# A change to a kernel

A Trainium2 kernel in raw Bass. Each change is traced through the code before it is run; then its result is given, and at the end why.

## The inputs

From the reference program:

~~~python
kernel_name = 'mk_decoder_postln_d1_seqx_r8_0bb897'
~~~

The reference program's inputs, by name, type and shape:

~~~text
x: float32 [8, 256, 128]
ctx_1024: float32 [8, 1601, 128]
L0_attn_Wq: float32 [128, 128]
L0_attn_Wk: float32 [128, 128]
L0_attn_Wv: float32 [128, 128]
L0_attn_Wp: float32 [128, 128]
L0_attn_pos_emb_k: float32 [256, 8]
L0_xattn_Wq: float32 [128, 128]
L0_xattn_Wk: float32 [128, 128]
L0_xattn_Wv: float32 [128, 128]
L0_xattn_Wo: float32 [128, 128]
L0_ffn_Wr: float32 [128, 8]
L0_ffn_W1: float32 [8, 128, 512]
L0_ffn_W2: float32 [8, 512, 128]
~~~

## The kernel

This version passes the check below. Parts that the changes do not touch are left out, as marked.

~~~python
import concourse.bass as bass
from concourse import mybir
from contextlib import ExitStack
def decoder_layer(nc, x, ctx_in, w_self, pos_emb, w_cross, w_router, w1, w2, out):
    f32, bf16, i32 = mybir.dt.float32, mybir.dt.bfloat16, mybir.dt.int32
    ALU = mybir.AluOpType
    ACT = mybir.ActivationFunctionType
    AX = mybir.AxisListType.X
    P = 128
    B, S, D = x.shape
    TK = ctx_in.shape[1]
    HD = pos_emb.shape[1]
    H = D // HD
    R = pos_emb.shape[0] // 2
    E, _, FF = w1.shape
    ST = S // P
    TT = -(-TK // P)
    LAST0 = TK - P
    OVER = (TT - 1) * P - LAST0
    TP = -(-TK // 4) * 4
    CAP = int(1.25 * B * S / E)
    SCALE = float(HD) ** -0.5
    EPS = 1e-5
    G = 4
    HG = H // G
    NP = 3
    KR = NP * NP * HD
    KM = KR + NP
    V1 = HD + 1
    LAG = 6
    SLOTS = -(-TT // 2)
    BLK = SLOTS * H
    NCH = 4
    C0 = [TK * c // NCH for c in range(NCH + 1)]
# ... lines 35 to 37 left out
    NTOK = B * ST
# ... lines 39 to 42 left out
    for s in range(16):
        for k in range(SLOTS):
# ... lines 45 to 58 left out
            if 6 <= s <= 9 and k in (3, 6):
                use(s, k, ("kp", "vp")[(s - 6) // 2], 2 * ((s - 6) % 2) + (k == 6))
# ... lines 61 to 65 left out
    assert NU % 2 == 0
    index = {(n, a): u for u, (_, _, n, a) in enumerate(uses)}
    slot_uses = {}
    for s, k, n, a in uses:
        slot_uses.setdefault((s, k), []).append((n, a))
    ctx = ExitStack()
    with ctx:
        def sb(name, shape, dt=f32):
# ... lines 74 to 82 stand in the diff
        d_rel = nc.dram_tensor("d_rel", (G, ST, P, HG * RW), f32).ap()
        d_so = nc.dram_tensor("d_so", (B, H, V1, S), f32).ap()
        d_o = nc.dram_tensor("d_o", (B, H, V1, S), f32).ap()
        d_disp = nc.dram_tensor("d_disp", (E * CAP, D), f32).ap()
        d_eout = nc.dram_tensor("d_eout", (E * CAP, D), f32).ap()
        ident = sb("ident", [P, P])
        ones_bf = sb("ones_bf", [P, P], bf16)
        upper = sb("upper", [P, P], bf16)
        vmask = sb("vmask", [P, 1])
        minus_half = sb("minus_half", [P, NTOK])
        rank = sb("rank", [P, E])
# ... lines 94 to 97 left out
        etab = bias_raw[0:HD, 13 * D:17 * D]
        etmp = bias_raw[0:HD, 17 * D:21 * D]
        epart = bias_raw[0:HD, 21 * D:27 * D].bitcast(bf16).rearrange("p (c r) -> p c r", c=NP)
        wT = sb("wT", [P, 8, D])
        WQ, WK, WV, WP, XQ, XK, XV, XO = range(8)
        wr = sb("wr", [P, E])
        posr = sb("posr", [P, 2, HD])
        estack = sb("estack", [KR, 4 * P], bf16)
# ... lines 106 to 108 left out
        sq = sb("sq", [KR, H, S], bf16)
        sk = sb("sk", [KR, H, S], bf16)
        sv = sb("sv", [P, ST, H, V1])
# ... lines 112 to 127 left out
        ctxs = sb("ctxs", [P, TT, D])
        ctxT = sb("ctxT", [P, TK])
        k32 = sb("k32", [P, TP])
        tmp32 = sb("tmp32", [P, TP])
        kp = sb("kp", [P, NP, TP], bf16)
        qkp, qp = kp[:, :, 0:2 * S], kp[:, :, 0:S]
        vst = sb("vst", [P, G, TT, HG, V1])
        ks_raw = sb("ks_raw", [P, H * TP], bf16)
        ks = ks_raw[0:KM, :].rearrange("p (h t) -> p h t", h=H)
        qs = sb("qs", [KM, H, S], bf16)
        vb = sb("vb", [P, G, TT, HG, V1])
# ... lines 139 to 142 left out
        mp = sb("mp", [HG * ST, NP, P], bf16)
# ... lines 144 to 155 left out
        pe_ = sb("pe_", [P, ST, E])
        pmx = sb("pmx", [P, ST])
        psm = sb("psm", [P, ST])
        oh = sb("oh", [P, ST, E])
        okk = sb("okk", [P, ST])
        ohb = sb("ohb", [P, ST, E], bf16)
        acc = sb("acc", [P, 2, E], bf16)
        cum = sb("cum", [P, ST, E])
# ... lines 164 to 172 left out
        NR = -(-CAP // P)
        FT = FF // P
        ks32, over = ks_raw[:].bitcast(f32), [0]
        def later(*shape):
            n, at = 1, over[0]
            for d in shape:
                n *= d
            over[0] += n
            assert over[0] <= H * TP // 2
            names = "abc"[:len(shape)]
            return ks32[:, at:at + n].rearrange(f"p ({' '.join(names)}) -> p {' '.join(names)}",
                                                **dict(zip(names, shape)))
        w1s = later(2, FF)
        w2s = later(2, FT * D).rearrange("p i (f d) -> p i f d", f=FT)
        ein = later(2, NR, D)
        einT = later(2, CAP)
        hT = later(2, FT, CAP)
        eo = later(2, NR, D)
        comb = later(NTOK, D)
        st3 = sb("st3", [P, NTOK, 6])
        mv3 = sb("mv3", [P, NTOK, 2])
        rs3 = sb("rs3", [P, NTOK])
        banks = [ctx.enter_context(nc.psum_tensor(f"bank{i}", [P, 512], f32)) for i in range(8)]
        b_sc = banks[0:2]
        b_mx = banks[2:4]
# ... lines 198 to 209 stand in the diff
        s_zero = sem("dispatch_zeroed")
        s_x = sem("x_loaded")
        s_ctx = sem("ctx_loaded")
        s_full = [sem("side_bank0_written"), sem("side_bank1_written")]
        s_read = [sem("side_bank0_read"), sem("side_bank1_read")]
        s_sqp = sem("self_parts_steps")
        s_sqd = sem("self_parts_stored")
        s_sst = sem("self_stacks_loaded")
# ... lines 218 to 231 left out
        s_qp = sem("q_parts_steps")
        s_qd = sem("q_parts_stored")
        s_kp = sem("k_parts_steps")
        s_kd = sem("k_parts_stored")
        s_ql = [sem(f"q_stack_loaded_{g}") for g in range(G)]
        s_kl = [sem(f"k_stack_loaded_{g}") for g in range(G)]
# ... lines 238 to 260 left out
        s_disp = sem("dispatch_rows_ready")
        s_x2c = sem("x2_kept")
        s_sct = sem("tokens_dispatched")
        s_ew = [sem("expert_weights_loaded_0"), sem("expert_weights_loaded_1")]
        s_et = sem("expert_rows_transposed")
        s_etc = sem("expert_rows_kept")
        s_eh = sem("expert_hidden_written")
        s_ehs = sem("expert_hidden_kept_scalar")
        s_ehv = sem("expert_hidden_kept_vector")
        s_eow = sem("expert_output_written")
        s_eo = sem("expert_output_kept")
        s_es = sem("expert_output_stored")
        s_cc = sem("combination_rows_filled")
        s_g = sem("combination_rows_gathered")
        s_cch = sem("combination_vector_steps")
        s_res = sem("result_ready")
        s_out = sem("output_stored")
        s_passed = {e: sem(f"waits_passed_{n}") for e, n in (
            (mybir.EngineType.SP, "sp"), (mybir.EngineType.Pool, "pool"), (mybir.EngineType.DVE, "dve"))}
        def wait_alone(eng, s, v):
            eng.wait_ge(s, v).then_inc(s_passed[eng.engine], 1)
        def wait(eng, s, v):
            if isinstance(v, int):
                if v > 0:
                    eng.wait_ge(s, v)
            elif eng.engine in (mybir.EngineType.SP, mybir.EngineType.Pool):
                wait_alone(eng, s, v)
            else:
                eng.wait_ge(s, v)
        class Steps:
            def __init__(self, eng, s, per, alone=False):
                self.eng, self.s, self.per, self.k, self.alone = eng, s, per, 0, alone
            def link(self, b, ins):
                self.k = self.k % self.per + 1
                ins.then_inc(self.s, 1)
                if self.alone and not isinstance(b, int):
# ... lines 297 to 318 left out
        def run(eng, maxima, attend, finish, side, maxt):
            def period(b, prev=True, cur=True, nxt=True):
                for s in range(H):
                    for k in range(SLOTS):
# ... lines 323 to 336 left out
            for s in range(H):
                for k in range(SLOTS):
                    side(0, s, k)
            period(0, prev=False)
            with eng.Fori(1, B - 1) as b:
                period(b)
            period(B - 1, nxt=False)
            period(B, cur=False, nxt=False)
# ... lines 345 to 347 left out
        NPC = 4
# ... lines 349 to 351 left out
        def _(sp):
# ... lines 353 to 355 left out
            sp.dma_start(posr[:], pos_emb.rearrange("(r p) d -> p r d", p=P)).then_inc(s_win, 16)
            wait(sp, s_ep, NPC)
            sp.dma_start(d_e.rearrange("a d r -> d a r"), epart[:]).then_inc(s_ed, 16)
            wait(sp, s_ed, 16)
            for c in range(NP):
                sp.dma_start(estack[c * NP * HD:(c + 1) * NP * HD, :],
                             d_e.rearrange("a d r -> (a d) r")).then_inc(s_est, 16)
            wait(sp, s_const, NCONST)
# ... lines 364 to 387 stand in the diff
                    sp.dma_start(xin[:], x[bass.ds(b, 1)].rearrange("o (t p) d -> p (o t) d", p=P)
                                 ).then_inc(s_x, 16)
                    for n in (2, 3):
                        wait_full(sp, b - 1, "ctxT", n)
                    sp.dma_start(ctxs[:, 0:TT - 1, :], ctx_in[bass.ds(b, 1), 0:(TT - 1) * P, :]
# ... lines 393 to 409 stand in the diff
                            for n in (2, 3):
                                wait_read(sp, b, "qe", g * 8 + st * HG + n)
                            wait(sp, s_bias[g % 2][st], 16 * (2 * (b - 1) + g // 2 + 1))
                            sp.dma_start(d_rel[g, st], qe[:, st]).then_inc(s_rel[g % 2][st], 16)
                    if (s, k) == ((3, 1), (4, 1), (6, 1), (8, 1))[g]:
                        wait(sp, s_z, ST * (H * b + HG * (g - 1)))
                        for st in range(ST):
                            wait(sp, s_rel[g % 2][st], 16 * (2 * b + g // 2 + 1))
                            sp.dma_start(bias[:, g % 2, st],
                                         bass.AP(tensor=d_rel.tensor, offset=(g * ST + st) * P * HG * RW + P,
# ... lines 420 to 428 left out
                if k == SLOTS - 1:
# ... lines 430 to 436 left out
            def store(b, raw, scratch, p, done):
                sp.dma_start(scratch[bass.ds(b, 1), 2 * p:2 * p + 2].rearrange("o h e s -> e (o h) s"),
                             raw[:, p % 2]).then_inc(done[p % 2], 16)
            def spread(b, num, den, scratch, stored, done):
                for i in range(2):
                    wait(sp, stored[i], 16 * H // 4 * (b + 1))
                sp.dma_start(num[:], scratch[bass.ds(b, 1), :, 0:HD].rearrange("o h d s -> (o h) d s")
                             ).then_inc(done, 16)
                sp.dma_start(den[:], scratch[bass.ds(b, 1), :, HD].rearrange("o h s -> (o h) s").unsqueeze(1)
                             .to_broadcast([H, HD, S])).then_inc(done, 16)
# ... lines 447 to 450 left out
            def maxima(b, s, k):
                if (s, k) == (1, SLOTS - 1):
                    stacks(b, 2)
                if (s, k) == (5, SLOTS - 1):
                    stacks(b, 3)
                if k == 4 and s in (HG, 2 * HG, 3 * HG):
                    rows(b, s // HG - 1)
            def finish(b, s, k):
                if (s, k) == (0, 4):
                    rows(b, G - 1)
# ... lines 461 to 465 left out
            def rows(b, g):
                wait(sp, s_md, 16 * (G * b + g + 1))
                sp.dma_start(qs[KR:KM, g * HG:(g + 1) * HG, :].rearrange("r h s -> r (h s)"),
                             d_m[bass.ds(b, 1), :, g * HG:(g + 1) * HG]
                             .rearrange("o c h t s -> (o c) (h t s)")).then_inc(s_ml[g], 16)
            run(sp, maxima, attend, finish, side, nothing)
            wait(sp, s_pv, B * BLK)
            def experts(e2):
                for i in range(2):
                    e = e2 * 2 + i
                    wait(sp, s_eow, e)
                    sp.dma_start(w1s[:, i, :], w1[bass.ds(e, 1)].rearrange("o d f -> (o d) f")
                                 ).then_inc(s_ew[i], 16)
                    sp.dma_start(w2s[:, i], w2[bass.ds(e, 1)].rearrange("o (t p) d -> p (o t) d", p=P)
                                 ).then_inc(s_ew[i], 16)
                    wait(sp, s_sct, 16 * NTOK)
                    for r in range(NR):
# ... lines 483 to 493 stand in the diff
            for j in range(0, NTOK, 4):
                wait(sp, s_res, j // 4 + 1)
                sp.dma_start(out.rearrange("b (t p) d -> p (b t) d", p=P)[:, j:j + 4, :],
                             comb[:, j:j + 4, :]).then_inc(s_out, 16)
            wait(sp, s_out, 16 * NTOK // 4)
        @block.gpsimd
        def _(pool):
            nc.gpsimd.memset(ident[:], 0.0).then_inc(s_const, 1)
            nc.gpsimd.memset(upper[:], 1.0).then_inc(s_const, 1)
            nc.gpsimd.memset(vmask[:], 1.0).then_inc(s_const, 1)
            nc.gpsimd.memset(zeros[:], 0.0).then_inc(s_const, 1)
            nc.gpsimd.iota(rank[:], pattern=[[-1, E]], base=E, channel_multiplier=0,
# ... lines 506 to 511 left out
            nc.gpsimd.affine_select(out=vmask[:], in_=vmask[:], compare_op=ALU.is_ge, fill=0.0, base=-OVER,
                                    pattern=[[0, 1]], channel_multiplier=1).then_inc(s_const, 1)
            nc.gpsimd.memset(minus_half[:], -0.5)
            nc.gpsimd.memset(ones_bf[:], 1.0).then_inc(s_const, 1)
            def deviation(n, mv, rs, step, done):
                nc.gpsimd.tensor_scalar(rs, mv, EPS, None, ALU.add).then_inc(step, 1)
                wait(pool, step, n + 1)
                nc.gpsimd.tensor_tensor(rs, rs, minus_half[:, 0:rs.shape[1]], ALU.pow).then_inc(done, 1)
            def split(b, src, tmp, part, steps):
                steps.link(b, nc.gpsimd.tensor_copy(part(0), src))
                steps.link(b, nc.gpsimd.tensor_tensor(tmp, src, part(0), ALU.subtract))
# ... lines 523 to 551 stand in the diff
                if (s, k) == (13, 5):
# ... lines 553 to 562 stand in the diff
                wait(pool, s_m32, G * b + g + 1)
                wait(pool, s_md, 16 * (G * b + g))
                split(G * b + g, m32[:], mt[:], lambda a: mp[:, a, :], m_steps)
                pool.dma_start(d_m[bass.ds(b, 1), :, g * HG:(g + 1) * HG].rearrange("o c h t s -> (h t) (o c) s"),
                               mp[:]).then_inc(s_md, 16)
            def finish(b, s, k):
                if (s, k) == (7, 6):
                    wait(pool, s_mv2, b + 1)
                    deviation(b, mv2[:, :, 1], rs2[:], s_rch[1], s_rs2)
                if (s, k) == (10, 4):
                    wait(pool, s_disp, b + 1)
                    wait(pool, s_zero, 16 * (E * CAP // (5 * P)))
                    for st in range(ST):
                        nc.gpsimd.indirect_dma_start(
                            out=d_disp, out_offset=bass.IndirectOffsetOnAxis(ap=slot_i[:, st:st + 1], axis=0),
                            in_=x2[:, st, :], in_offset=None, bounds_check=E * CAP - 1,
                            oob_is_err=False).then_inc(s_sct, 16)
                    nc.gpsimd.tensor_copy(xall[:, bass.ds(b * ST, ST), :], x2[:])
                    nc.gpsimd.tensor_copy(slots[:, bass.ds(b * ST, ST)], slot_i[:])
                    nc.gpsimd.tensor_copy(fac[:, bass.ds(b * ST, ST)], fac1[:]).then_inc(s_x2c, 1)
                    wait(pool, s_sct, 16 * ST * (b + 1))
            run(pool, nothing, nothing, finish, side, maxt)
            wait(pool, s_x2c, B)
            wait(pool, s_pv, B * BLK)
# ... lines 587 to 592 stand in the diff
                    out=comb[:, j, :], out_offset=None, in_=d_eout,
                    in_offset=bass.IndirectOffsetOnAxis(ap=slots[:, j:j + 1], axis=0),
                    bounds_check=E * CAP - 1, oob_is_err=False).then_inc(s_g, 16)
            wait(pool, s_g, 16 * NTOK)
            for n in range(NTOK // 4):
                wait(pool, s_mv3, n + 1)
                deviation(n, mv3[:, 4 * n:4 * n + 4, 1], rs3[:, 4 * n:4 * n + 4], s_rch[2], s_rs3)
        @block.scalar
        def _(act):
# ... lines 602 to 608 left out
            def side(b, s, k):
                for name, arg in slot_uses.get((s, k), ()):
                    if name == "xT":
                        keep(b, name, arg, xT[:], S)
                    if name == "qk":
                        wait(act, s_qp, NPC * b)
                        keep(b, name, arg, qk32[:], 2 * S)
                    if name == "ctxT":
# ... lines 617 to 619 left out
                        else:
                            nc.scalar.copy(ctxT[:, (TT - 1) * P:TK], bank[:, OVER:P]).then_inc(read, 1)
                    if name == "kp":
                        keep(b, name, arg, k32[:, C0[arg]:C0[arg + 1]], C0[arg + 1] - C0[arg])
# ... lines 624 to 628 left out
                    if name == "x1T":
                        keep(b, name, arg, x1T[:], S)
                    if name == "cq":
                        keep(b, name, arg, q32, S)
                if 4 <= s <= 11 and k in (3, 4):
                    h = 2 * (s - 4) + k - 3
                    act.wait_ge(s_nb, H * b + h + 1)
                    for st in range(ST):
# ... lines 637 to 642 stand in the diff
                wait(act, s_pv, n - 1)
# ... lines 644 to 651 stand in the diff
                    wait(act, s_od[h // 2 % 2], 16 * (H // 4 * b + h // 4))
                nc.scalar.copy(oraw[:, h // 2 % 2, h % 2, :],
                               b_o[h % 2 * 32:h % 2 * 32 + V1, 0:S]).then_inc(s_oc, 1)
            def maxt(b, g):
                act.wait_ge(s_mT, G * b + g + 1)
                wait(act, s_mp, NPC * (G * b + g))
                nc.scalar.copy(m32[:], b_fin[0:HG * ST, 0:P]).then_inc(s_m32, 1)
            def finish(b, s, k):
                if (s, k) == (6, 0):
                    keep_head(b, H - 1)
# ... lines 662 to 668 left out
            def experts(e2):
                for i in range(2):
                    e = e2 * 2 + i
                    act.wait_ge(s_et, e + 1)
                    nc.scalar.copy(einT[:, i, :], banks[0][:, 0:CAP]).then_inc(s_etc, 1)
                    for f in range(0, FT, 2):
                        act.wait_ge(s_eh, e * FT + f + 1)
                        nc.scalar.activation(hT[:, i, f, :], banks[1 + f][:, 0:CAP], ACT.Relu).then_inc(s_ehs, 1)
            experts(0)
            with act.Fori(1, E // 2) as e2:
                experts(e2)
        @block.vector
# ... lines 681 to 703 stand in the diff
                steps.link(b, last)
                for t in tiles:
                    last = nc.vector.bn_aggr(mv[:, t, :], stats[:, t, :])
                last.then_inc(done, 1)
            def normalize(y, mv, rs, dst, tiles):
                for t in tiles:
                    last = nc.vector.tensor_scalar(dst[:, t, :], y[:, t, :], mv[:, t, 0:1], rs[:, t:t + 1],
                                                   ALU.subtract, ALU.mult)
                return last
            def side(b, s, k):
                if (s, k) == (12, 5):
                    dve.wait_ge(s_son, 32 * (b + 1))
                    dch.link(b, nc.vector.reciprocal(soden[:], soden[:]))
                    nc.vector.tensor_tensor(soT[:], sonum[:], soden[:], ALU.mult).then_inc(s_so, 1)
                for name, arg in slot_uses.get((s, k), ()):
                    if name == "v":
                        bank, read = wait_full(dve, b, name, arg)
                        nc.vector.tensor_copy(sv[:, :, :, 0:HD],
                                              bank[:, 0:ST * D].rearrange("p (t h d) -> p t h d", t=ST, h=H)
                                              ).then_inc(read, 1)
                    if name == "vp":
                        wait(dve, s_vl[G - 1], 16 * b)
                        bank, read = wait_full(dve, b, name, arg)
                        for t in range(4 * arg, min(4 * arg + 4, TT)):
                            src = bank[:, (t % 4) * D:(t % 4 + 1) * D].rearrange("p (g h d) -> p g h d", g=G, h=HG)
                            if t < TT - 1:
                                last = nc.vector.tensor_copy(vst[:, :, t, :, 0:HD], src)
                            else:
                                last = nc.vector.tensor_scalar(vst[:, :, t, :, 0:HD], src, vmask[:, 0:1], None,
                                                               ALU.mult)
                        last.then_inc(read, 1)
                    if name == "sc":
# ... lines 736 to 748 left out
                        nc.vector.tensor_scalar(snb[:, h, :], smx[:, h, :], -SCALE, None, ALU.mult).then_inc(s_nb, 1)
# ... lines 750 to 769 left out
            def maxima(b, h, k):
                for i in ((k,) if k < SLOTS - 1 else (k, k + 1)):
# ... lines 772 to 775 left out
                if k == SLOTS - 1 and h % HG == HG - 1:
# ... lines 777 to 780 left out
            def finish(b, s, k):
                if (s, k) == (7, 1):
                    dve.wait_ge(s_on, 32 * (b + 1))
                    fch.link(b, nc.vector.reciprocal(oden[:], oden[:]))
                    nc.vector.tensor_tensor(oT[:], onum[:], oden[:], ALU.mult).then_inc(s_or, 1)
                if (s, k) == (7, 5):
                    dve.wait_ge(s_fw, NF * b + 1)
                    dve.wait_ge(s_x1c, b + 1)
                    nc.vector.tensor_tensor(y2[:], b_fin[:, 0:ST * D].rearrange("p (t d) -> p t d", t=ST),
                                            xall[:, bass.ds(b * ST, ST), :], ALU.add).then_inc(s_fr, 1)
# ... lines 791 to 795 left out
                if (s, k) == (9, 0):
                    dve.wait_ge(s_fw, NF * b + 3)
                    logits = b_fin[:, 0:ST * E].rearrange("p (t e) -> p t e", t=ST)
                    fch.link(b, nc.vector.tensor_reduce(lmx[:], logits, AX, ALU.max))
                    nc.vector.tensor_tensor(pe_[:], logits, lmx[:].unsqueeze(2).to_broadcast([P, ST, E]),
                                            ALU.subtract).then_inc(s_fr, 1)
                if (s, k) == (9, 3):
# ... lines 803 to 805 left out
                    fch.link(b, nc.vector.tensor_tensor(oh[:], pe_[:], pmx[:].unsqueeze(2).to_broadcast([P, ST, E]),
                                                        ALU.is_equal))
                    fch.link(b, nc.vector.tensor_tensor(oh[:], oh[:],
                                                        rank[:].unsqueeze(1).to_broadcast([P, ST, E]), ALU.mult))
                    nc.vector.reciprocal(psm[:], psm[:])
                    fch.link(b, nc.vector.tensor_reduce(okk[:], oh[:], AX, ALU.max))
                    nc.vector.tensor_tensor(fac1[:], pmx[:], psm[:], ALU.mult)
                    nc.vector.tensor_tensor(ohb[:], oh[:], okk[:].unsqueeze(2).to_broadcast([P, ST, E]),
                                            ALU.is_equal).then_inc(s_oh, 1)
                if (s, k) == (10, 2):
                    dve.wait_ge(s_fw, NF * b + 4)
                    nc.vector.tensor_tensor(cum[:], b_fin[:, 0:ST * E].rearrange("p (t e) -> p t e", t=ST), ohb[:],
                                            ALU.mult).then_inc(s_fr, 1)
                    dve.wait_ge(s_fr, NF * b + 4)
                    nc.vector.tensor_reduce(pos[:], cum[:], AX, ALU.add)
                    fch.link(b, nc.vector.tensor_tensor(acc[:, 0], acc[:, 0], ohb[:, 0, :], ALU.add))
                    nc.vector.tensor_scalar(kept[:], pos[:], float(CAP), None, ALU.is_le)
                    nc.vector.tensor_scalar(base[:], okk[:], -float(CAP), float(E * CAP - 1), ALU.mult, ALU.add)
                    fch.link(b, nc.vector.tensor_tensor(acc[:, 0], acc[:, 0], ohb[:, 1, :], ALU.add))
                    nc.vector.tensor_tensor(base[:], base[:], pos[:], ALU.add)
                    fch.link(b, nc.vector.tensor_scalar(koff[:], kept[:], -OOB, OOB, ALU.mult, ALU.add))
                    nc.vector.tensor_scalar(fac1[:], fac1[:], -1.0, None, ALU.add)
                    fch.link(b, nc.vector.tensor_tensor(slot_i[:], base[:], koff[:], ALU.add))
                    fch.link(b, nc.vector.tensor_tensor(fac1[:], fac1[:], kept[:], ALU.mult))
                    nc.vector.tensor_scalar(fac1[:], fac1[:], 1.0, None, ALU.add).then_inc(s_disp, 1)
            run(dve, maxima, nothing, finish, side, nothing)
            def experts(e2):
                for i in range(2):
                    e = e2 * 2 + i
                    for f in range(1, FT, 2):
                        dve.wait_ge(s_eh, e * FT + f + 1)
                        nc.vector.tensor_scalar(hT[:, i, f, :], banks[1 + f][:, 0:CAP], 0.0, None,
                                                ALU.max).then_inc(s_ehv, 1)
                    dve.wait_ge(s_eow, e + 1)
                    full = CAP // P
                    nc.vector.tensor_copy(eo[:, i, 0:full, :],
                                          banks[5 + i][:, 0:full * D].rearrange("p (t d) -> p t d", t=full)
                                          ).then_inc(s_eo, 1)
                    n = CAP - full * P
                    nc.vector.tensor_copy(eo[0:n, i, full, :], banks[5 + i][0:n, full * D:(full + 1) * D]
                                          ).then_inc(s_eo, 1)
            experts(0)
            with dve.Fori(1, E // 2) as e2:
                experts(e2)
            cch = Steps(dve, s_cch, 2)
            for n in range(NTOK // 4):
                tiles = range(4 * n, 4 * n + 4)
                dve.wait_ge(s_g, 16 * NTOK)
                for t in tiles:
                    last = nc.vector.scalar_tensor_tensor(comb[:, t, :], comb[:, t, :], fac[:, t:t + 1],
                                                          xall[:, t, :], ALU.mult, ALU.add)
# ... lines 857 to 862 left out
        def _(pe):
            pe.wait_ge(s_const, NCONST)
            pe.wait_ge(s_win, 16 * 10)
            for w in range(8):
                last = nc.tensor.transpose(banks[w // 4][:, (w % 4) * D:(w % 4 + 1) * D], wraw[:, w, :], ident[:])
                if w % 4 == 3:
                    last.then_inc(s_wt, 1)
            for r in range(2):
# ... lines 871 to 877 stand in the diff
                if name == "xT":
                    pe.wait_ge(s_x, 16 * (b + 1))
                if name == "ctxT" and arg == 0:
                    pe.wait_ge(s_ctx, 32 * (b + 1))
                if name == "qk":
                    wait_read(pe, b, "xT")
                if name == "kp" and arg == 0:
                    for n in (2, 3):
                        wait_read(pe, b, "ctxT", n)
                if name == "qe" and arg == 0:
                    pe.wait_ge(s_sst, 16 * (1 + NP) * (b + 1))
                    pe.wait_ge(s_est, 16 * NP)
# ... lines 890 to 912 left out
                if name == "ctxT":
                    for t in range(4 * arg, min(4 * arg + 4, TT)):
                        last = nc.tensor.transpose(bank[:, (t % 4) * P:(t % 4 + 1) * P], ctxs[:, t, :], ident[:])
                if name == "kp":
                    last = mm(bank[:, 0:C0[arg + 1] - C0[arg]], wT[:, XK, :], ctxT[:, C0[arg]:C0[arg + 1]])
                if name == "vp":
                    for t in range(4 * arg, min(4 * arg + 4, TT)):
                        t0 = t * P if t < TT - 1 else LAST0
                        last = mm(bank[:, (t % 4) * D:(t % 4 + 1) * D], ctxT[:, t0:t0 + P], wT[:, XV, :])
                if name == "qe":
                    g, st, n = arg // 8, arg % 8 // HG, arg % HG
                    e0 = (ST - 1 - st) * P
                    last = mm(bank[:, 0:RW], sq[:, g * HG + n, st * P:(st + 1) * P], estack[:, e0:e0 + RW])
                if name == "sc":
                    for st in range(ST):
                        last = mm(bank[:, st * S:(st + 1) * S], sq[:, arg, st * P:(st + 1) * P], sk[:, arg, :])
# ... lines 929 to 933 left out
                if name == "pv":
                    for n in range(2):
                        for jt in range(ST):
                            last = mm(bank[0:V1, n * S:(n + 1) * S], sv[:, jt, 2 * arg + n, :],
# ... lines 938 to 941 left out
                if name == "x1T":
                    for st in range(ST):
                        last = nc.tensor.transpose(bank[:, st * P:(st + 1) * P], x1[:, st, :], ident[:])
                if name == "cq":
                    last = mm(bank[:, 0:S], wT[:, XQ, :], x1T[:])
                last.then_inc(full, 1)
            def side(b, s, k):
# ... lines 949 to 958 stand in the diff
                    mm(b_mx[i % 2][:, 0:C0[c + 1] - C0[c]], qs[0:KR, h, st * P:(st + 1) * P],
                       ks[0:KR, h, C0[c]:C0[c + 1]]).then_inc(s_l1, 1)
            def maxt(b, g):
                pe.wait_ge(s_nm, G * b + g + 1)
                wait(pe, s_m32, G * b + g)
                if g in (1, 2):
                    wait(pe, s_fr, NF * (b - 1) + (1 if g == 1 else NF))
# ... lines 966 to 968 left out
            def scores(b, h, k):
                n = b * BLK + h * SLOTS + k
                i, g = h * SLOTS + k, h // HG
# ... lines 972 to 974 left out
                for t in range(2 * k, min(2 * k + 2, TT)):
                    t0 = t * P if t < TT - 1 else LAST0
                    last = mm(b_sc[i % 2][:, (t % 2) * S:(t % 2 + 1) * S], ks[:, h, t0:t0 + P], qs[:, h, :])
                last.then_inc(s_l2, 1)
            def attend(b, h, k):
                n = b * BLK + h * SLOTS + k
                i, g = h * SLOTS + k, h // HG
                if isinstance(b, int) and (b, h, k) == (0, 0, 0):
                    scores(b, h, k)
                if k < SLOTS - 1:
                    scores(b, h, k + 1)
                elif h < H - 1:
                    scores(b, h + 1, 0)
                elif not (isinstance(b, int) and b == B - 1):
# ... lines 989 to 994 left out
                for t in range(2 * k, min(2 * k + 2, TT)):
                    last = mm(b_o[h % 2 * 32:h % 2 * 32 + V1, 0:S], vb[:, g, t, h % HG, :],
                              pr[:, i % 2, (t % 2) * S:(t % 2 + 1) * S], start=t == 0, stop=t == TT - 1, shared=True)
                last.then_inc(s_pv, 1)
            def finish(b, s, k):
                def bank_free(j, maxima_done):
                    if j:
                        wait(pe, s_fr, NF * b + j)
                    if maxima_done is not None:
# ... lines 1004 to 1016 left out
                if (s, k) == (8, 6):
                    bank_free(2, None)
                    for st in range(ST):
                        last = mm(b_fin[:, st * E:(st + 1) * E], x2T[:, st * P:(st + 1) * P], wr[:])
                    last.then_inc(s_fw, 1)
                if (s, k) == (10, 1):
                    pe.wait_ge(s_oh, b + 1)
                    bank_free(3, None)
                    mm(b_fin[:, 0:E], upper[:], ohb[:, 0, :], stop=False)
                    mm(b_fin[:, 0:E], ones_bf[:], acc[:, 0], start=False)
                    mm(b_fin[:, E:2 * E], upper[:], ohb[:, 1, :], stop=False)
                    mm(b_fin[:, E:2 * E], ones_bf[:], ohb[:, 0, :], start=False, stop=False)
                    mm(b_fin[:, E:2 * E], ones_bf[:], acc[:, 0], start=False).then_inc(s_fw, 1)
            def last_maxt(b, n):
                if isinstance(b, int) and b == B - 1:
                    return G * B
                return G * (b + 1) + n
            run(pe, maxima, attend, finish, side, maxt)
            def experts(e2):
                for i in range(2):
                    e = e2 * 2 + i
                    pe.wait_ge(s_ew[i], 16 * (2 + NR) * (e2 + 1))
                    wait(pe, s_etc, e)
                    for r in range(NR):
                        n = min(P, CAP - r * P)
                        last = nc.tensor.transpose(banks[0][:, r * P:r * P + n], ein[0:n, i, r, :], ident[0:n, 0:n])
                    last.then_inc(s_et, 1)
                    pe.wait_ge(s_etc, e + 1)
                    wait(pe, s_ehs, e * (FT // 2))
                    wait(pe, s_ehv, e * (FT // 2))
                    for f in range(FT):
                        mm(banks[1 + f][:, 0:CAP], w1s[:, i, f * P:(f + 1) * P], einT[:, i, :]).then_inc(s_eh, 1)
                    pe.wait_ge(s_ehs, (e + 1) * (FT // 2))
                    pe.wait_ge(s_ehv, (e + 1) * (FT // 2))
                    wait(pe, s_eo, 2 * e)
                    for r in range(NR):
                        n = min(P, CAP - r * P)
                        for f in range(FT):
                            last = mm(banks[5 + i][0:n, r * D:(r + 1) * D], hT[:, i, f, r * P:r * P + n],
                                      w2s[:, i, f, :], start=f == 0, stop=f == FT - 1)
                    last.then_inc(s_eow, 1)
            experts(0)
            with pe.Fori(1, E // 2) as e2:
                experts(e2)
_INS = ['x', 'ctx_1024', 'L0_attn_Wq', 'L0_attn_Wk', 'L0_attn_Wv', 'L0_attn_Wp', 'L0_attn_pos_emb_k',
        'L0_xattn_Wq', 'L0_xattn_Wk', 'L0_xattn_Wv', 'L0_xattn_Wo', 'L0_ffn_Wr', 'L0_ffn_W1', 'L0_ffn_W2']
def kernel(**inputs):
# ... lines 1064 to 1069 left out
    for name in _INS:
        a = _np.ascontiguousarray(inputs[name])
        arrays[f"in_{name}_dram"] = a
        ap[name] = nc.dram_tensor(f"in_{name}_dram", a.shape, _mybir.dt.from_np(a.dtype), kind="ExternalInput").ap()
    out = nc.dram_tensor("out_0_dram", inputs["x"].shape, _mybir.dt.float32, kind="ExternalOutput").ap()
# ... lines 1075 to 1080 left out
~~~

## The check

Each version is built for the chip and then run in the instruction-level simulator with its race detector on. The run must end, and the outputs must be finite and agree with the reference within bounds. A version can fail by a data race, a semaphore race, a deadlock, NaN or inf, wrong values, a read of memory that it has not written, or a refusal by the build. The simulator fills memory that was never written with NaN and refuses most reads of bytes that still belong to an earlier tile.

## Change 1, to the kernel above

~~~diff
--- before.py
+++ after.py
@@ -74,9 +74,9 @@
             return ctx.enter_context(nc.sbuf_tensor(name, shape, dt))
         def sem(name):
             return ctx.enter_context(nc.semaphore(name))
-        d_sq = nc.dram_tensor("d_sq", (B, NP, NP, HD, H, S), bf16).ap()
+        d_sq = nc.dram_tensor("d_sq", (B, NP, HD, H, S), bf16).ap()
         d_sk = nc.dram_tensor("d_sk", (B, NP, HD, H, S), bf16).ap()
-        d_q = nc.dram_tensor("d_q", (B, NP, NP, HD, H, S), bf16).ap()
+        d_q = nc.dram_tensor("d_q", (B, NP, HD, H, S), bf16).ap()
         d_k = nc.dram_tensor("d_k", (B, NP, HD, H, TP), bf16).ap()
         d_m = nc.dram_tensor("d_m", (B, NP, H, ST, P), bf16).ap()
         d_e = nc.dram_tensor("d_e", (NP, HD, 4 * P), bf16).ap()
@@ -198,12 +198,14 @@
         b_o = banks[4]
         b_side = banks[5:7]
         b_fin = banks[7]
+        NET = 4
         NCONST = 9
         s_win = sem("weights_loaded")
         s_const = sem("constants_made")
         s_wt = sem("weights_transposed")
         s_wtc = sem("weight_transposes_kept")
         s_etab = sem("position_table_steps")
+        s_ones = sem("ones_made")
         s_ep = sem("position_parts_steps")
         s_ed = sem("position_parts_stored")
         s_est = sem("position_stack_loaded")
@@ -364,24 +366,34 @@
             for c in range(E * CAP // (5 * P)):
                 sp.dma_start(d_disp[c * 5 * P:(c + 1) * 5 * P].rearrange("(p a) d -> p (a d)", p=P),
                              zeros[:]).then_inc(s_zero, 16)
+            def store_part(b, scratch, part, c, steps, done):
+                if steps is not None:
+                    wait(sp, steps, NPC * b + (1, 3, 4)[c])
+                sp.dma_start(scratch[bass.ds(b, 1), c].rearrange("o d h s -> h (o d) s"), part).then_inc(done, 16)
+            def load_by_first(b, rows, scratch, done):
+                for c in range(NP):
+                    sp.dma_start(rows[c * NP * HD:(c + 1) * NP * HD].rearrange("r h s -> r (h s)"),
+                                 scratch[bass.ds(b, 1), c].rearrange("o d h s -> (o d) (h s)").unsqueeze(0)
+                                 .to_broadcast([NP, HD, rows.shape[1] * rows.shape[2]])).then_inc(done, 16)
+            def load_by_second(b, rows, scratch, done):
+                sp.dma_start(rows.rearrange("r h s -> r (h s)"),
+                             scratch[bass.ds(b, 1)].rearrange("o a d h s -> (o a d) (h s)").unsqueeze(0)
+                             .to_broadcast([NP, NP * HD, rows.shape[1] * rows.shape[2]])).then_inc(done, 16)
             def stacks(b, g, q=True, kv=True):
                 wait(sp, s_pv, (b - 1) * BLK + (g + 1) * HG * SLOTS)
                 if kv:
+                    wait(sp, s_ones, 2)
                     wait(sp, s_kd, 16 * NP * (b + 1))
-                    for c in range(NP):
-                        sp.dma_start(ks[c * NP * HD:(c + 1) * NP * HD, g * HG:(g + 1) * HG, :]
-                                     .rearrange("r h t -> r (h t)"),
-                                     d_k[bass.ds(b, 1), :, :, g * HG:(g + 1) * HG, :]
-                                     .rearrange("o a d h t -> (o a d) (h t)")).then_inc(s_kl[g], 16)
+                    load_by_second(b, ks[0:KR, g * HG:(g + 1) * HG, :], d_k[:, :, :, g * HG:(g + 1) * HG, :],
+                                   s_kl[g])
                     for n in (2, 3):
                         wait_read(sp, b, "vp", n)
                     sp.dma_start(vb[:, g].rearrange("p t h e -> p (t h e)"),
                                  vst[:, g].rearrange("p t h e -> p (t h e)")).then_inc(s_vl[g], 16)
                 if q:
-                    wait(sp, s_qd, 16 * NP * NP * (b + 1))
-                    sp.dma_start(qs[0:KR, g * HG:(g + 1) * HG, :].rearrange("r h s -> r (h s)"),
-                                 d_q[bass.ds(b, 1), :, :, :, g * HG:(g + 1) * HG, :]
-                                 .rearrange("o c a d h s -> (o c a d) (h s)")).then_inc(s_ql[g], 16)
+                    wait(sp, s_qd, 16 * NP * (b + 1))
+                    load_by_first(b, qs[0:KR, g * HG:(g + 1) * HG, :], d_q[:, :, :, g * HG:(g + 1) * HG, :],
+                                  s_ql[g])
             def side(b, s, k):
                 if (s, k) == (0, 0):
                     wait(sp, s_mv1, b)
@@ -393,17 +405,21 @@
                                  .rearrange("o (t p) d -> p (o t) d", p=P)).then_inc(s_ctx, 16)
                     sp.dma_start(ctxs[:, TT - 1, :], ctx_in[bass.ds(b, 1), LAST0:TK, :]
                                  .rearrange("o p d -> (o p) d")).then_inc(s_ctx, 16)
-                if (s, k) == (1, 0):
-                    wait(sp, s_sqd, 16 * (NP * NP + NP) * (b + 1))
+                if (s, k) == (0, 6):
+                    for c in range(NP):
+                        store_part(b, d_sq, qkp[:, c, 0:S], c, s_sqp, s_sqd)
+                        store_part(b, d_sk, qkp[:, c, S:2 * S], c, None, s_sqd)
+                    wait(sp, s_sqd, 16 * 2 * NP * (b + 1))
                     for arg in (H - 2, H - 1):
                         wait_full(sp, b - 1, "sc", arg)
-                    sp.dma_start(sq[:].rearrange("r h s -> r (h s)"),
-                                 d_sq[bass.ds(b, 1)].rearrange("o c a d h s -> (o c a d) (h s)")
-                                 ).then_inc(s_sst, 16)
+                    load_by_first(b, sq[:], d_sq, s_sst)
+                    load_by_second(b, sk[:], d_sk, s_sst)
+                if (s, k) == (8, 2):
                     for c in range(NP):
-                        sp.dma_start(sk[c * NP * HD:(c + 1) * NP * HD].rearrange("r h s -> r (h s)"),
-                                     d_sk[bass.ds(b, 1)].rearrange("o a d h s -> (o a d) (h s)")
-                                     ).then_inc(s_sst, 16)
+                        store_part(b, d_k, kp[:, c, :], c, s_kp, s_kd)
+                if (s, k) == (13, 6):
+                    for c in range(NP):
+                        store_part(b, d_q, qp[:, c, :], c, s_qp, s_qd)
                 for g in range(G):
                     for st in range(ST):
                         if (s, k) == ((2 + g, 3), (3 + g, 0))[st]:
@@ -483,11 +499,6 @@
                         n = min(P, CAP - r * P)
                         sp.dma_start(ein[0:n, i, r, :], d_disp[bass.ds(e * CAP + r * P, n), :]
                                      ).then_inc(s_ew[i], 16)
-                    wait(sp, s_eo, 2 * (e + 1))
-                    for r in range(NR):
-                        n = min(P, CAP - r * P)
-                        sp.dma_start(d_eout[bass.ds(e * CAP + r * P, n), :], eo[0:n, i, r, :]
-                                     ).then_inc(s_es, 16)
             experts(0)
             with sp.Fori(1, E // 2) as e2:
                 experts(e2)
@@ -523,29 +534,20 @@
                 steps.link(b, nc.gpsimd.tensor_copy(part(1), tmp))
                 steps.link(b, nc.gpsimd.tensor_tensor(part(2), tmp, part(1), ALU.subtract))
             esteps = Steps(pool, s_ep, NPC)
-            wait(pool, s_etab, 6)
+            wait(pool, s_etab, NET)
             split(0, etab[:], etmp[:], lambda a: epart[:, a, :], esteps)
             self_steps, q_steps = Steps(pool, s_sqp, NPC), Steps(pool, s_qp, NPC)
             k_steps, m_steps = Steps(pool, s_kp, NPC), Steps(pool, s_mp, NPC)
             def side(b, s, k):
                 if (s, k) == (0, 5):
                     wait_read(pool, b, "qk")
-                    wait(pool, s_qd, 16 * NP * NP * b)
+                    wait(pool, s_qd, 16 * NP * b)
                     split(b, qk32[:], tmp32[:, 0:2 * S], lambda a: qkp[:, a, :], self_steps)
-                    for c in range(NP):
-                        for a in range(NP):
-                            pool.dma_start(d_sq[bass.ds(b, 1), c, a].rearrange("o d h s -> h (o d) s"),
-                                           qkp[:, c, 0:S]).then_inc(s_sqd, 16)
-                        pool.dma_start(d_sk[bass.ds(b, 1), c].rearrange("o d h s -> h (o d) s"),
-                                       qkp[:, c, S:2 * S]).then_inc(s_sqd, 16)
                 if (s, k) == (8, 1):
                     for n in (2, 3):
                         wait_read(pool, b, "kp", n)
-                    wait(pool, s_sqd, 16 * (NP * NP + NP) * (b + 1))
+                    wait(pool, s_sqd, 16 * 2 * NP * (b + 1))
                     split(b, k32[:], tmp32[:], lambda a: kp[:, a, :], k_steps)
-                    for c in range(NP):
-                        pool.dma_start(d_k[bass.ds(b, 1), c].rearrange("o d h t -> h (o d) t"),
-                                       kp[:, c, :]).then_inc(s_kd, 16)
                 if (s, k) == (13, 0):
                     wait(pool, s_mv1, b + 1)
                     deviation(b, mv1[:, :, 1], rs1[:], s_rch[0], s_rs1)
@@ -553,10 +555,6 @@
                     wait_read(pool, b, "cq")
                     wait(pool, s_kd, 16 * NP * (b + 1))
                     split(b, q32, tmp32[:, 0:S], lambda a: qp[:, a, :], q_steps)
-                    for c in range(NP):
-                        for a in range(NP):
-                            pool.dma_start(d_q[bass.ds(b, 1), c, a].rearrange("o d h s -> h (o d) s"),
-                                           qp[:, c, :]).then_inc(s_qd, 16)
                     wait(pool, s_x1, 1 * (b + 1))
                     nc.gpsimd.tensor_copy(xall[:, bass.ds(b * ST, ST), :], x1[:]).then_inc(s_x1c, 1)
             def maxt(b, g):
@@ -587,6 +585,17 @@
             nc.gpsimd.tensor_copy(comb[:].rearrange("p t d -> p (t d)"),
                                   xall[:].rearrange("p t d -> p (t d)")).then_inc(s_cc, 1)
             wait(pool, s_cc, 1)
+            def experts(e2):
+                for i in range(2):
+                    e = e2 * 2 + i
+                    wait(pool, s_eo, 2 * (e + 1))
+                    for r in range(NR):
+                        n = min(P, CAP - r * P)
+                        pool.dma_start(d_eout[bass.ds(e * CAP + r * P, n), :], eo[0:n, i, r, :]
+                                       ).then_inc(s_es, 16)
+            experts(0)
+            with pool.Fori(1, E // 2) as e2:
+                experts(e2)
             wait(pool, s_es, 16 * NR * E)
             for j in range(NTOK):
                 nc.gpsimd.indirect_dma_start(
@@ -637,6 +646,17 @@
                         nc.scalar.activation(zp[:, h % 2, st, :], zp[:, h % 2, st, :], ACT.Exp,
                                              bias=snb[:, h, st:st + 1], scale=SCALE).then_inc(s_sp, 1)
             def attend(b, h, k):
+                if isinstance(b, int) and (b, h, k) == (0, 0, 0):
+                    probs(b, h, k)
+                if k < SLOTS - 1:
+                    probs(b, h, k + 1)
+                elif h < H - 1:
+                    probs(b, h + 1, 0)
+                elif not (isinstance(b, int) and b == B - 1):
+                    probs(b + 1, 0, 0)
+                if k == 2 and h:
+                    keep_head(b, h - 1)
+            def probs(b, h, k):
                 n = b * BLK + h * SLOTS + k
                 w = S * min(2, TT - 2 * k)
                 act.wait_ge(s_l2, n + 1)
@@ -644,8 +664,6 @@
                 i = h * SLOTS + k
                 nc.scalar.activation(pr[:, i % 2, 0:w], b_sc[i % 2][:, 0:w], ACT.Exp,
                                      scale=SCALE).then_inc(s_pr, 1)
-                if k == 2 and h:
-                    keep_head(b, h - 1)
             def keep_head(b, h):
                 act.wait_ge(s_pv, b * BLK + (h + 1) * SLOTS)
                 if h % 2 == 0:
@@ -681,23 +699,22 @@
         def _(dve):
             dch, fch = Steps(dve, s_dch, NDC, alone=True), Steps(dve, s_fch, NFC, alone=True)
             dve.wait_ge(s_const, NCONST)
-            nc.vector.memset(ks[64:KM, :, :], 1.0)
-            nc.vector.memset(k32[:, TK:TP], 0.0)
-            nc.vector.memset(acc[:], 0.0)
-            nc.vector.memset(sv[:, :, :, HD], 1.0)
-            nc.vector.memset(vst[:, :, :, :, HD], 1.0).then_inc(s_etab, 1)
-            dve.wait_ge(s_etab, 1)
-            nc.vector.tensor_scalar(vst[:, :, TT - 1, :, HD],
-                                    vst[:, :, TT - 1, :, HD],
-                                    vmask[:, 0:1], None, ALU.mult).then_inc(s_etab, 1)
             dve.wait_ge(s_wt, 3)
             pT_neg, pT_pos = banks[2][0:HD, P:2 * P], banks[2][0:HD, 0:P]
             nc.vector.tensor_scalar(etab[:, P:2 * P], pT_neg, 2.0, None, ALU.mult).then_inc(s_etab, 1)
             nc.vector.tensor_scalar(etab[:, 2 * P:3 * P], pT_pos, 2.0, None, ALU.mult).then_inc(s_etab, 1)
-            dve.wait_ge(s_etab, 4)
+            dve.wait_ge(s_etab, 2)
             nc.vector.tensor_copy(etab[:, 0:P], etab[:, P:P + 1].to_broadcast([HD, P])).then_inc(s_etab, 1)
             nc.vector.tensor_copy(etab[:, 3 * P:4 * P],
                                   etab[:, 3 * P - 1:3 * P].to_broadcast([HD, P])).then_inc(s_etab, 1)
+            nc.vector.memset(sv[:, :, :, HD], 1.0)
+            nc.vector.memset(k32[:, TK:TP], 0.0)
+            nc.vector.memset(acc[:], 0.0)
+            nc.vector.memset(vst[:, :, :, :, HD], 1.0).then_inc(s_ones, 1)
+            dve.wait_ge(s_ones, 1)
+            nc.vector.tensor_scalar(vst[:, :, TT - 1, :, HD], vst[:, :, TT - 1, :, HD],
+                                    vmask[:, 0:1], None, ALU.mult)
+            nc.vector.memset(ks[64:KM, :, :], 1.0).then_inc(s_ones, 1)
             def moments(b, steps, y, stats, mv, done, tiles):
                 for t in tiles:
                     last = nc.vector.bn_stats(stats[:, t, :], y[:, t, :])
@@ -871,7 +888,6 @@
                 last = nc.tensor.transpose(banks[2][0:HD, r * P:(r + 1) * P], posr[:, r, :], ident[:])
             last.then_inc(s_wt, 1)
             pe.wait_ge(s_wtc, 2)
-            pe.wait_ge(s_etab, 6)
             def mm(dst, lhsT, rhs, start=True, stop=True, shared=False):
                 return nc.tensor.matmul(dst, lhsT, rhs, start=start, stop=stop, skip_group_check=shared)
             def product(b, name, arg):
@@ -949,10 +965,12 @@
                 for name, arg in slot_uses.get((s, k), ()):
                     product(b, name, arg)
             def maxima(b, h, k):
+                if isinstance(b, int) and (b, h, k) == (0, 0, 0):
+                    pe.wait_ge(s_etab, NET)
                 if k == 0 and h % HG == 0:
                     g = h // HG
-                    pe.wait_ge(s_kl[g], 16 * NP * (b + 1))
-                    pe.wait_ge(s_ql[g], 16 * (b + 1))
+                    pe.wait_ge(s_kl[g], 16 * (b + 1))
+                    pe.wait_ge(s_ql[g], 16 * NP * (b + 1))
                 for i in ((k,) if k < SLOTS - 1 else (k, k + 1)):
                     st, c = i // NCH, i % NCH
                     wait(pe, s_l1r, NL1 * b + 8 * h + i - 1)
~~~

### Trace

1. The diff, hunk by hunk.
   - `d_sq` and `d_q` lose one NP axis.
   - New `NET = 4` and semaphore `s_ones`.
   - SP gains `store_part`, `load_by_first` and `load_by_second`. `stacks` waits `s_ones` 2 and uses new counts on `s_kl`, `s_ql` and `s_qd`.
   - SP `side` stores the q/k parts at (0,6), (8,2) and (13,6), and the sq/sk loads move from (1,0) to (0,6).
   - SP `experts` loses the `eo` to `d_eout` stores. Pool loses its q/k part stores and gains an `experts` loop with the `eo` stores.
   - ACT `attend` runs `probs` one step ahead.
   - DVE memsets move behind the etab work. PE's `s_etab` wait moves into `maxima`, with new stack counts.

2. Stack contents. Row layout is c·NP·HD + a·HD + d. Before, `d_sq[c, a]` held part c for every a, so row (c,a,d) was part c. `load_by_first` takes `scratch[.., c]` and broadcasts it over NP into rows `c*NP*HD` onward, again part c. `load_by_second` broadcasts the (a d) block three times, so row (c,a,d) is part a, as the three loads did. The destination is 2-D and the source 3-D with equal element counts; `den` is already filled from a `to_broadcast([H, HD, S])` source. The rows agree.

3. Counts. `s_sst` gets 3 + 1 DMAs, and PE waits `16 * (1 + NP)` = 64 per batch. `s_kl[g]` gets 1 and `s_ql[g]` gets 3, matching 16 and 48. `s_sqd` gets 6, matching 96; `s_kd` and `s_qd` get 3 each, matching 48. Every printed waiter agrees.

4. Can a part be stored before it is made? `split` links p0 (1), tmp (2), p1 (3), p2 (4), and `store_part` waits `(1, 3, 4)[c]` plus 4b. For b=0 that is 1, 3, 4; for b=1 it is 5, 7, 8. The sk half shares the instruction and follows the same wait. Reuse of `kp`: Pool at (8,1) waits `s_sqd` 96(b+1), at (13,5) `s_kd` 48(b+1), and at (0,5) `s_qd` 48b. All of these are full completion counts for stores that SP issues in earlier slots, so nothing is overwritten early and no cycle shows.

5. The moved memsets. `s_etab` now gets 2 + 2 = 4, equal to NET. Pool's `split` of `etab` waits 4. PE's first write to `b_mx` (bank 2, which DVE reads as `pT_*`) comes after `wait_ge(s_etab, NET)`. The `vst` mask follows `wait_ge(s_ones, 1)`; the `ks` memset increments last, and SP waits 2 before loading `ks` or reading `vst`. Does the `k32[:, TK:TP]` memset reach Pool at (8,1)? Pool waits for ACT's kp keeps. The last of those is at s=7, after ACT waited `s_nb` at s=4, which DVE posts after its memsets. The Trainium skill's PSUM page calls the VectorE queue strict FIFO. That chain orders the pad. `acc` reaches PE through `s_oh`.

6. ACT one step ahead. First trip: `probs(0,0,0)` waits `s_l2` 1 and `probs(0,0,1)` waits 2; PE's `attend(0,0,0)` issues both scores before its pv. For step n+1 the `s_pv` wait is n, meaning pv n-1 is done, which is PE's previous attend. `pr` and `b_sc` alternate on i%2. `keep_head(b, h-1)` at k=2 still precedes the first pv of head h+1, which reuses that half. At (b,15,6) both engines step to b+1 under the same condition, and the last batch stops on both. The order of calls within a slot is in lines left out; the printed lines show no cycle.

7. The expert stores. DVE writes `eo[:, i, 0:full, :]` and `eo[0:n, i, full, :]`, each incrementing `s_eo`. Its only waits are `s_eh` for the hidden tiles and `dve.wait_ge(s_eow, e + 1)`. The DVE expert body is printed whole. Pool now waits `s_eo` 2(e+1) and issues the stores from `eo[0:n, i, r, :]` with `s_es`. `i` has two values, so e=0 and e=2 share `eo[:, 0]`.

8. What holds DVE's e=2 copy back until the e=0 store has read `eo[:, 0]`? `s_es` is waited once, by Pool, at `16 * NR * E` after all experts. DVE's copy needs `s_eow` 3. PE needs `s_ew[0]` from the SP loads of e=2, `s_etc`, `s_ehs`, `s_ehv`, and `wait(pe, s_eo, 2 * e)` = 4. SP's loads need `s_eow` 2 and `s_sct`, which finished earlier. No link passes through Pool's issue of the e=0 store, still less its completion. `s_eo` = 4 says that DVE wrote e=1, not that Pool moved.

9. Did the earlier form have a link? SP waited `s_eo` 2(e+1), issued the e=0 store, and only then issued the loads of e=1 and e=2 on its own queue. PE waited for those loads, and DVE waited for PE. So the DVE copy followed the issue of the store, with later transfers of the same queue completed between. The Trainium skill's DMA page says that a later descriptor's completion in one queue of one SDMA engine guarantees that the earlier one has finished reading, though nothing orders across engines. The old form therefore had at least this queue chain, and it passed. Moving the stores to Pool cuts that chain completely: a Pool descriptor may still be reading `eo[:, 0]` while DVE writes it.

10. Does the loop reach this? `experts(0)` covers e=0,1, and `Fori(1, E // 2)` begins at e2=1 with e=2,3, on the same buffers. The pair recurs on every later trip. Other expert buffers are clear: `w1s`, `w2s` and `ein` wait for `s_eow` e, and PE finished expert e-2 by then. `d_eout` is read after the full `s_es`. `comb` is a separate region, filled before `s_cc`.

11. Weighing. The stack reshaping, part stores, memset move and ACT lookahead close on printed lines. The unordered pair is the Pool DMA read of `eo[:, i]` for expert e against the DVE write for e+2. It exists on every schedule as a missing ordering, even where timing would leave the values right. The forecast is a reported data race on `eo` in the expert phase.

Verdict before the run: it fails with a data race (chance of passing: 7 in 100).

### Result

The version failed with a data race.

~~~text
RaceCondition: Single-core race (core 0)
WRITE(ks_raw) without proper synchronization with prior op READ(ks_raw) that updates expert_output_stored to 16, but this WRITE only waited on expert_output_stored >= 0. The prior op is SDMA packets on SWDGE queue 0 (qPoolDynamic) engines 0,1,2,3,4,5,6,7,8,9,10,11,12,13,14,15 (#48 on engine 0).
Prior Instruction I-1515 :  PL DMACopy wait:S[expert_output_kept]>=2 out=[dt.float32@d_eout_set:[[128, 128], [1, 128]]] in=[dt.float32@ks_raw_set+6016:[[12832, 128], [1, 128]]] queue=qPoolDynamic mode=Copy oob_is_err=True cce_op=AluOpType.bypass single_packet=False ant_dge_precooked=False  update:S[expert_output_stored]+=16
Current Instruction I-5841 : DVE TensorCopy wait:S[expert_output_written]>=R[DVE_tmp_5838] out=[dt.float32@ks_raw_set+6016:[[12832, 128], [1, 256]]] in=[dt.float32@bank5_set:[[512, 128], [1, 256]]]  update:S[expert_output_kept]++1
~~~

## Trying a fix

Step 8 found it: the `READ(ks_raw)` is Pool's e=0 store from `eo[:, 0]`, the `WRITE` is DVE's e=2 copy, and DVE never waits on `expert_output_stored`. DVE must wait for `s_es` at `16 * NR * e`; a smaller count could be filled by expert e-1's stores.

~~~diff
--- before.py
+++ after.py
@@ -854,4 +854,5 @@
                         nc.vector.tensor_scalar(hT[:, i, f, :], banks[1 + f][:, 0:CAP], 0.0, None,
                                                 ALU.max).then_inc(s_ehv, 1)
+                    wait(dve, s_es, 16 * NR * e)
                     dve.wait_ge(s_eow, e + 1)
                     full = CAP // P
~~~

Before writing `eo` for expert e, DVE now sees every store through expert e-1 complete, which includes e-2 on the same half. Expert e's increments follow that wait through `s_eo`, so none is uncounted in flight. Pool needs only earlier DVE copies for those stores, so no cycle forms. For e=0 the helper skips the wait. The remaining risk is wrong values or a later race that the first report hid. Chance of passing: 91 in 100.

The patched version passed the check.

The run confirms that `wait(dve, s_es, 16 * NR * e)` removes the race and brings no deadlock in the simulator; the patched version was not run on a chip. It cures the fault with more order than needed: the copy for e also waits for the store of e-1, in the other half, and gives up that overlap. With one semaphore for both halves the larger count is needed; a semaphore for each half would let DVE wait for the stores of e-2 alone. "Pool needs only earlier DVE copies" is false: `s_x2c`, `s_pv` and `s_cc` stand ahead too, though they close no cycle.

## Why change 1 failed

The deciding rule, from the Trainium skill's DMA page, is that the ordering a kernel author has for a DMA is its completion semaphore at the full count. Before the change the write of a reused half of `eo` was held behind the issue of its store by SP's queue order: SP issued the store ahead of the loads that PE, and through PE also DVE, waited for. Within one ring, which is one queue of one DMA engine, a later packet's write comes after an earlier packet's read, so the completed loads vouched for the store's reads on the rings that they shared. Change 1 issues the store from Pool, and DVE waits neither for `s_es` nor for anything that follows the store. A chip could therefore store expert 2's rows in expert 0's place (not run).

The trace in hindsight. The forecast was right. Step 8 decided it, and its counts recount correctly: `s_eow` 3, `s_eo` 2·2 = 4, SP's `s_eow` 2. Step 9 rightly names the lost SP queue chain. Step 6 rested partly on left-out lines: it said so for the slot order, but not for PE's waits in `scores`, which are left out too. The patched version leaves the stacks, part stores, moved memsets and `probs` lookahead alone and passed. That supports steps 2 to 6 in the simulator.

To carry over. When DMA stores move from one issuing queue to another, list the ordering that the old queue gave by placing each store ahead of loads that later work waits for. Then check that the next writer of each reused source buffer is ordered after the store's reads, for example by the store's full completion count, or by the full completion of later DMAs that have packets on every ring that the store uses.
